# A change to a kernel

A Trainium2 kernel in raw Bass. Each change is traced through the code before it is run; then its result is given, and at the end why.

## The kernel

This version passes the check below. Parts that the changes do not touch are left out, as marked.

~~~python
from contextlib import ExitStack
import concourse.bass as bass
from concourse import mybir
ALU = mybir.AluOpType
ACT = mybir.ActivationFunctionType
AX = mybir.AxisListType
F32 = mybir.dt.float32
F32R = mybir.dt.float32r
BF16 = mybir.dt.bfloat16
I32 = mybir.dt.int32
U8 = mybir.dt.uint8
P = 128
# ... lines 13 to 15 left out
LEAK = 0.01
def since(eng, sem, count):
    if isinstance(count, int) and count <= 0:
        return
    eng.wait_ge(sem, count)
def quads(eng, n, body):
    for s in range(4):
        body(0, s)
    with eng.Fori(1, n // 4 - 1) as i:
        for s in range(4):
            body(i, s)
    for s in range(4):
        body(n // 4 - 1, s)
# ... lines 29 to 33 left out
def moe_attention(nc, x, cond, fside, mask, wt, wg, w_gate, w_up, w_down, sw_gate, sw_up, sw_down,
                  g_in, null_bias, wq, wkv, wo, g_out, out):
    NB, S, H = x.shape
    E, _, M = w_gate.shape
    G = cond.shape[1]
    SM = sw_gate.shape[1]
    KC = H // P
    MC = M // P
    NT = NB * S
# ... lines 43 to 48 stand in the diff
    ys_dram = nc.dram_tensor("ys_dram", (NSLOT * P, H), F32, kind="Internal").ap()
    base = (nc.sbuf_base + 31) // 32 * 32
    end = nc.sbuf_usable_end
    ctx = ExitStack()
# ... lines 53 to 56 left out
    def sb(where, name, shape, dt):
        size = {F32: 4, F32R: 4, I32: 4, BF16: 2, U8: 1}[dt]
        for d in shape[1:]:
            size *= d
        t = nc.alloc_sbuf_tensor_at(name, shape, dt, offset=cursor[where][1])
        cursor[where][1] += (size + 31) // 32 * 32
        assert cursor[where][1] <= end, (name, cursor[where][1] - end)
        return t
    EXPERT_BYTES = E * (KC * 2 * M + MC * H) * 4
    WORK_BYTES, ROUTE_BYTES = 44 * 1024, 14 * 1024 + 512
    SHARED_BYTES = 2 * (KC * 2 * SM + SM // P * H) * 4
# ... lines 68 to 75 left out
    region("attn_b", cursor["work"][0])
    region("attn_c", cursor["route"][0])
    wgu = sb("experts", "wgu", [P, E, KC, 2 * M], F32)
    wdn = sb("experts", "wdn", [P, E, MC, H], F32)
    raw = [sb("stage", f"raw{j}", [P, KC, SM], F32) for j in range(3)]
    sh_w = [[sb("shared", f"sw{j}{half}", [P, KC, SM], F32R) for half in "hl"] for j in range(3)]
    xb = sb("work", "xb", [P, 4, H], F32)
    xT0 = sb("work", "xT0", [P, 2, KC, P], F32)
    region("prep", cursor["work"][1])
    xTh = sb("work", "xTh", [P, 2, KC, P], F32R)
    xTl = sb("work", "xTl", [P, 2, KC, P], F32R)
    act_h = sb("work", "act_h", [P, 2, SM], F32)
    hTh = sb("work", "hTh", [P, KC, P], F32R)
    hTl = sb("work", "hTl", [P, KC, P], F32R)
    prep_end = cursor["work"][1]
# ... lines 91 to 96 stand in the diff
    ones_f = sb("route", "ones_f", [NB, P], F32)
    tok = sb("tiny", "tok", [P, NB], F32)
    rank8 = sb("route", "rank8", [P, E], F32)
# ... lines 100 to 102 left out
    wt_row = sb("route", "wt_row", [E, H], F32)
    wg_row = sb("route", "wg_row", [E, G], F32)
    cond_row = sb("route", "cond_row", [NB, G], F32)
    wtT = sb("route", "wtT", [P, KC, E], F32)
    wgT = sb("route", "wgT", [G, E], F32)
    condT = sb("route", "condT", [G, NB], F32)
    glog = sb("route", "glog", [NB, E], F32)
    gdiag = sb("route", "gdiag", [NB, NB, E], F32)
    r = {k: sb("route", "r_" + k, [P, NB, E], F32) for k in ("logit", "oh1", "oh2", "a", "b")}
    picks = sb("route", "picks", [P, NB, E], BF16)
    c = {k: sb("tiny", "c_" + k, [P, NB], F32) for k in ("max1", "max2", "t", "sum", "w1", "w2", "p")}
# ... lines 114 to 116 left out
    pos = sb("tiny", "pos", [P, NB, 2], I32)
    e_of_slot = sb("tiny", "e_of_slot", [P, 4 + NSLOT], I32)
    cur_pos = sb("tiny", "cur_pos", [P, 4, 2], I32)
    cur_tok = sb("tiny", "cur_tok", [P, 4, 1], F32)
    id_row = sb("tiny", "id_row", [NSLOT, P], F32)
    idx = sb("tiny", "idx", [P, NSLOT], I32)
    cur_idx = sb("tiny", "cur_idx", [P, 4, 1], I32)
    yb = mixb
    NH = null_bias.shape[0]
    D = G
# ... lines 127 to 173 left out
    spare = sb("tiny", "spare", [1, 6], F32)
    cur_y = sb("tiny", "cur_y", [P, 4, 2], I32)
    assert cursor["attn_c"][1] <= cursor["tiny"][0] and cursor["prep"][1] <= prep_end
    x1_dram = nc.dram_tensor("x1_dram", (NT, H), F32, kind="Internal").ap()
    ps = [ctx.enter_context(nc.psum_tensor(f"bank{j}", [P, 512], F32)) for j in range(8)]
    T_, H_, L_, D_ = ps[0], ps[1], ps[2], ps[3]
    GB, UB = ps[4:6], ps[6:8]
    names = {}
    def sem(name):
        names[name] = ctx.enter_context(nc.semaphore(name))
        return names[name]
    consts = sem("consts_written")
    small_in = sem("small_inputs_in")
    raw_in = [sem(f"shared_raw_in{j}") for j in range(3)]
    sh_hi, sh_lo = sem("shared_high_split"), sem("shared_low_split")
# ... lines 189 to 201 stand in the diff
    sg, lk, hd = sem("gate_scaled"), sem("leaky_done"), sem("hidden_done")
# ... lines 203 to 209 stand in the diff
    eht, ehc, edn, eyc = sem("e_h_turned"), sem("e_hT_copied"), sem("e_down_done"), sem("e_y_copied")
    ys_out = [sem(f"ys_stored{s}") for s in range(2)]
    N_FILLS, N_CONST = 5, 11
# ... lines 213 to 238 left out
    ORDER = (("x", "v", "k", "q0", "q1", "p0"), ("x", "v", "q2", "q3", "p0"))
    def event(i, s, what):
# ... lines 241 to 243 left out
        done = [(t, w) for t in range(4) for w in ORDER[t % 2] if 4 * i + t + ahead.get(w, 2) < NB]
# ... lines 245 to 247 left out
    def wait_apart(eng, sem, count, word):
        eng.wait_ge(sem, count)
        eng.memset(spare[:, word:word + 1], 0.0)
    N_ASMALL = 7
    def attention_sync(sp):
# ... lines 253 to 255 left out
        sp.dma_start(gout[:], g_out.rearrange("(a h) -> a h", a=1).to_broadcast([P, H])).then_inc(wo_in, 16)
        def load_mix(i, s):
# ... lines 258 to 262 left out
            sp.dma_start(x1[:, par, :], mix_dram[bass.ts(b, P), :]).then_inc(z_in[par], 16)
        def store_x1(i, s):
# ... lines 265 to 268 left out
            sp.dma_start(x1_dram[bass.ts(b, P), :], x1[:, par, :]).then_inc(x1_out[par], 16)
        def load_resid(i, s):
# ... lines 271 to 273 left out
            sp.dma_start(resid[:, par, :], x1_dram[bass.ts(b, P), :]).then_inc(rb_in[par], 16)
        def store_out(i, s):
# ... lines 276 to 279 left out
            sp.dma_start(out[bass.ds(b, 1)].rearrange("a s h -> (a s) h"), ob[:, par, :]).then_inc(o_out[par], 16)
# ... lines 281 to 299 left out
    def attention_gpsimd(pl):
        pl.wait_ge(bias_in, 16)
        pl.affine_select(out=bias[:], in_=bias[:], compare_op=ALU.is_ge, fill=NEG, base=0,
                         pattern=[[0, NH], [-1, P]], channel_multiplier=1).then_inc(a_const, 1)
        pl.memset(half_neg[:], -0.5).then_inc(a_const, 1)
        pl.memset(eps[:], EPS).then_inc(a_const, 1)
        pl.tensor_copy(ident_b[:], ident[:]).then_inc(a_const, 1)
# ... lines 307 to 312 left out
        pl.drain()
# ... lines 314 to 317 left out
        def gather(i, s):
# ... lines 319 to 328 left out
            if not (isinstance(i, int) and i == 0):
                pl.tensor_copy(cur_y[:, s, :], pos[:, bass.ds(b, 1), :].rearrange("p a b -> p (a b)"))
                pl.drain()
            for k, y in enumerate((y1, y2)):
                pl.indirect_dma_start(y[:, par, :], None, ys_dram,
                                      bass.IndirectOffsetOnAxis(ap=cur_y[:, s, k:k + 1], axis=0)).then_inc(y_in[par], 16)
        def scale_in(i, s):
# ... lines 336 to 339 left out
            pl.tensor_tensor(ln["ve"][:], ln["mv"][:, 1:2], eps[:], ALU.add).then_inc(ln_ve, 1)
            pl.wait_ge(ln_ve, b + 1)
            pl.tensor_tensor(ln["rs"][:], ln["ve"][:], half_neg[:], ALU.pow).then_inc(ln_rs, 1)
        def normal(i, s, hf):
# ... lines 344 to 346 left out
            pl.tensor_tensor(prob[:, hs, :], prob[:, hs, :],
                             a16["rs"][:, hs].unsqueeze(2).to_broadcast([P, NH // 2, P]), ALU.mult).then_inc(norm_ok, 1)
        def finish(i, s):
# ... lines 350 to 353 left out
            pl.tensor_tensor(fl["ve"][:], fl["mv"][:, 1:2], eps[:], ALU.add).then_inc(f_ve, 1)
# ... lines 355 to 357 left out
            pl.tensor_tensor(ob[:, par, :], ob[:, par, :], gout[:], ALU.mult).then_inc(f_g, 1)
            pl.wait_ge(f_g, b + 1)
            pl.wait_ge(rb_in[par], 8 * (b - par) + 16)
            pl.tensor_tensor(ob[:, par, :], ob[:, par, :], resid[:, par, :], ALU.add).then_inc(f_o, 1)
# ... lines 362 to 378 left out
    def wq_high(act, k):
        if k == 0:
            act.wait_ge(dd, NB)
        act.wait_ge(g8_ok, 1)
        act.wait_ge(wq_in[k % 2], 16 * (k // 2 + 1))
        act.activation(wqh[:, k, :], wq_raw[:, k % 2, :], ACT.Copy, scale=gin8[:, k:k + 1]).then_inc(wq_hi, 1)
# ... lines 385 to 388 left out
        act.activation(wkh[:, k, 3 * D:KW], wnull[:, k, :], ACT.Copy).then_inc(wk_hi, 1)
    def wq_low(dve, k):
        if k == 0:
            dve.wait_ge(a_small, 16 * N_ASMALL)
            dve.wait_ge(dd, NB)
            dve.tensor_scalar(gin8[:], gin[:], float(D) ** -0.5, None, ALU.mult).then_inc(g8_ok, 1)
# ... lines 395 to 397 left out
            dve.tensor_scalar(mneg[0:NB, :], mask_in[:].bitcast(U8), -1.0, -NEG, ALU.add, ALU.mult).then_inc(g8_ok, 1)
# ... lines 399 to 404 left out
        dve.scalar_tensor_tensor(null_tmp[:].rearrange("p (h d) -> p h d", d=D),
                                 wq_raw[:, k % 2, :].rearrange("p (h d) -> p h d", d=D), gin8[:, k:k + 1],
                                 nkb[:].unsqueeze(1).to_broadcast([P, NH, D]), ALU.mult, ALU.mult).then_inc(null_s, 1)
        dve.wait_ge(null_s, 2 * k + 1)
        dve.tensor_reduce(wnull[:, k, :], null_tmp[:].rearrange("p (h d) -> p h d", d=D), AX.X, ALU.add).then_inc(null_s, 1)
        dve.wait_ge(wq_hi, k + 1)
        dve.scalar_tensor_tensor(wql[:, k, :], wq_raw[:, k % 2, :], gin8[:, k:k + 1], wqh[:, k, :].bitcast(F32),
                                 ALU.mult, ALU.subtract).then_inc(wq_lo, 1)
# ... lines 413 to 419 left out
        dve.tensor_tensor(wkl[:, k, 3 * D:KW], wnull[:, k, :], wkh[:, k, 3 * D:KW].bitcast(F32),
                          ALU.subtract).then_inc(wk_lo, 1)
    SB = ps[0:4]
    OB = ps[4:6]
# ... lines 424 to 428 left out
    def evacuate(eng, kind):
        mine, done = (pj_hi, pj) if kind == "h" else (pj_lo, pj_hi)
        def bank(m, par):
            eng.wait_ge(done, m + 1)
            return AB[par]
        def x(i, s, m, par):
# ... lines 435 to 437 left out
            halves(eng, kind, xnh[:, q, :, cols], xnl[:, q, :, cols], src).then_inc(mine, 1)
# ... lines 439 to 456 left out
        def p0(i, s, m, par):
            halves(eng, kind, p0Th[:], p0Tl[:], bank(m, par)[:, 0:P]).then_inc(mine, 1)
        return x, v, k, q, p0
    def attention_scalar(act):
# ... lines 461 to 463 left out
        def exps(i, s, hf):
# ... lines 465 to 470 left out
            act.activation(a16["p0"][:, hs], a16["shift"][:, hs], ACT.Exp).then_inc(exp_d, 1)
        def pv(i, s):
# ... lines 473 to 475 left out
            for m in range(2):
# ... lines 477 to 480 left out
                act.activation(oTh[:, cs, :], OB[m][:].rearrange("p (c n) -> p c n", c=QC // 2), ACT.Copy).then_inc(pv_hi, 1)
        def turned(i, s):
            b = 4 * i + s
            for n in range(4):
                act.wait_ge(pt_d, 4 * b + n + 1)
                since(act, pv_d, 2 * b)
                act.activation(pTh[:, 4 * n:4 * n + 4, :], SB[n][:].rearrange("p (h n) -> p h n", h=4), ACT.Copy).then_inc(pt_hi, 1)
        def split_wo(n):
# ... lines 489 to 492 left out
            act.activation(woh[:, cs, :], wo_raw[:, cs, :], ACT.Copy).then_inc(wo_hi, 1)
        first(x, v, k, q, split_wo)
        act.wait_ge(nvw_done, 1)
        act.activation(woxh[0:NH, :], SB[0][0:NH, :], ACT.Copy).then_inc(wox_hi, 1)
# ... lines 497 to 533 left out
    def attention_vector(dve):
        dve.wait_ge(edn, NSLOT)
        x, v, k, q, p0 = evacuate(dve, "l")
        def norm_in(i, s):
# ... lines 538 to 542 left out
            dve.scalar_tensor_tensor(x1[:, par, :], y1[:, par, :], c["w1"][:, bass.ds(b, 1)], x1[:, par, :],
                                     ALU.mult, ALU.add).then_inc(ln_s, 1)
            dve.wait_ge(ln_s, 4 * b + 1)
            dve.scalar_tensor_tensor(x1[:, par, :], y2[:, par, :], c["w2"][:, bass.ds(b, 1)], x1[:, par, :],
                                     ALU.mult, ALU.add).then_inc(ln_s, 1)
# ... lines 548 to 551 left out
        def norm_apply(i, s):
# ... lines 553 to 556 left out
            dve.tensor_scalar(y1[:, par, :], x1[:, par, :], ln["mv"][:, 0:1], ln["rs"][:, 0:1],
                              ALU.subtract, ALU.mult).then_inc(xn_ok, 1)
        def scores(i, s, hf):
# ... lines 560 to 570 left out
            dve.scalar_tensor_tensor(a16["negm"][:, hs], a16["max"][:, hs], -1.0, nln[:, s, hs],
                                     ALU.mult, ALU.min).then_inc(neg_ok, 1)
            dve.wait_ge(neg_ok, 2 * b + hf + 1)
            dve.tensor_tensor(a16["shift"][:, hs], a16["negm"][:, hs], nln[:, s, hs], ALU.subtract).then_inc(shift_ok, 1)
        def sums(i, s, hf):
# ... lines 576 to 578 left out
            dve.tensor_tensor(a16["tot"][:, hs], a16["sum"][:, hs], a16["p0"][:, hs], ALU.add).then_inc(tot_ok, 1)
# ... lines 580 to 582 left out
            dve.tensor_tensor(p0pad[:, hs], a16["p0"][:, hs], a16["rs"][:, hs], ALU.mult).then_inc(p0_ok, 1)
# ... lines 584 to 600 left out
        def out_norm(i, s):
# ... lines 602 to 606 left out
            dve.tensor_scalar(ob[:, par, :], OB[0][:], fl["mv"][:, 0:1], fl["rs"][:, 0:1],
                              ALU.subtract, ALU.mult).then_inc(f_n, 1)
# ... lines 609 to 617 left out
        def between(n):
            if n < 4:
                (norm_apply if n % 2 else norm_in)(0, 2 + n // 2)
            if n >= 3:
                dve.wait_ge(wo_hi, n - 2)
                cs = slice(2 * (n - 3), 2 * (n - 2))
                dve.tensor_tensor(wol[:, cs, :], wo_raw[:, cs, :], woh[:, cs, :].bitcast(F32),
                                  ALU.subtract).then_inc(wo_lo, 1)
        first(x, v, k, q, between)
        dve.wait_ge(wox_hi, 1)
        dve.tensor_tensor(woxl[0:NH, :], SB[0][0:NH, :], woxh[0:NH, :].bitcast(F32), ALU.subtract).then_inc(wox_lo, 1)
# ... lines 629 to 650 left out
    def attention_tensor(pe):
# ... lines 652 to 654 left out
        def x(i, s, m, par):
# ... lines 656 to 658 left out
            for kk in range(KC):
                mm = pe.transpose(dst[:, kk * P:(kk + 1) * P], y1[:, j, kk * P:(kk + 1) * P], ident[:])
            mm.then_inc(pj, 1)
        def v(i, s, m, par):
            q_, cols = (s // 2) % 2, slice((s % 2) * P, (s % 2 + 1) * P)
            dst = bank(m, par)
            pe.wait_ge(pj_lo, m - 1 if isinstance(m, int) and m < FIRST else m)
            for kk in range(KC):
                mm = split3(pe, dst[:, 0:D + NH], (xnh[:, q_, kk, cols], xnl[:, q_, kk, cols]),
                            (wkh[:, kk, 2 * D:KW], wkl[:, kk, 2 * D:KW]), kk == 0, kk == KC - 1)
            mm.then_inc(pj, 1)
        def columns(dst, w, q_):
            for kk in range(KC):
                mm = split3(pe, dst, (w[0][:, kk, :], w[1][:, kk, :]), (xnh[:, q_, kk, :], xnl[:, q_, kk, :]),
# ... lines 673 to 677 left out
        def q(i, s, m, par, cc):
            dst = bank(m, par)
            for j in range(2):
                cols = slice((2 * cc + j) * P, (2 * cc + j + 1) * P)
                mm = columns(dst[:, j * 2 * P:(j + 1) * 2 * P], (wqh[:, :, cols], wql[:, :, cols]), (s // 2) % 2)
            mm.then_inc(pj, 1)
        def scores(i, s):
# ... lines 685 to 692 left out
            for n in range(4):
# ... lines 694 to 696 left out
                for cc in (2 * n, 2 * n + 1):
                    mm = split3(pe, SB[n][:, (cc % 2) * 2 * P:(cc % 2 + 1) * 2 * P],
# ... lines 699 to 701 left out
                mm.then_inc(sim_d, 1)
        def turn_probs(i, s):
            b = 4 * i + s
            for n in range(4):
                if n % 2 == 0:
                    pe.wait_ge(norm_ok, 2 * b + n // 2 + 1)
                for h in range(4 * n, 4 * n + 4):
                    mm = pe.transpose(SB[n][:, (h % 4) * P:(h % 4 + 1) * P], prob[:, h, :], ident[:])
                mm.then_inc(pt_d, 1)
# ... lines 711 to 713 left out
            pe.transpose(dst[:, 0:P], p0pad[:], ident[:]).then_inc(pj, 1)
        def pv(i, s):
# ... lines 716 to 718 left out
            for m in range(2):
# ... lines 720 to 723 left out
                for j in range(2):
                    hs = slice(8 * m + j, 8 * m + 8, 2)
                    mm = split3(pe, OB[m][:], (vzh[:, s, 2 * j:2 * j + 2, :].rearrange("p a d -> p (a d)"),
                                               vzl[:, s, 2 * j:2 * j + 2, :].rearrange("p a d -> p (a d)")),
                                (pTh[:, hs, :], pTl[:, hs, :]), j == 0, j == 1)
                mm.then_inc(pv_d, 1)
# ... lines 730 to 747 left out
        for cc in range(QC):
            mm = pe.matmul(SB[0][0:NH, :], nvsel[:, cc * NH:(cc + 1) * NH], wo_raw[:, cc, :],
                           start=(cc == 0), stop=(cc == QC - 1))
        mm.then_inc(nvw_done, 1)
# ... lines 752 to 755 left out
            projections(i, s, "vkq", v=v, k=k, q=q)
            out_projection(*at(i, s, -1))
            turn_probs(i, s)
# ... lines 759 to 764 stand in the diff
        pl.memset(below[:], 1.0).then_inc(consts, 1)
        pl.memset(ones_b[:], 1.0).then_inc(consts, 1)
        pl.memset(ones_f[:], 1.0).then_inc(consts, 1)
        pl.memset(zeros[:], 0.0).then_inc(consts, 1)
        pl.wait_ge(consts, N_FILLS)
        pl.affine_select(out=ident[:], in_=ident[:], compare_op=ALU.not_equal, fill=1.0, base=0,
                         pattern=[[-1, P]], channel_multiplier=1).then_inc(consts, 1)
        pl.affine_select(out=below[:], in_=below[:], compare_op=ALU.is_gt, fill=0.0, base=0,
                         pattern=[[1, P]], channel_multiplier=-1).then_inc(consts, 1)
        exact = dict(allow_small_or_imprecise_dtypes=True)
        pl.iota(tok[:], pattern=[[P, NB]], base=0, channel_multiplier=1, **exact).then_inc(consts, 1)
        pl.iota(rank8[:], pattern=[[-1, E]], base=E, channel_multiplier=0, **exact).then_inc(consts, 1)
        pl.iota(steps128[:], pattern=[[P, MAXT - 1]], base=P, channel_multiplier=0, **exact).then_inc(consts, 1)
        pl.iota(slots[:], pattern=[[1, NSLOT]], base=0, channel_multiplier=0, **exact).then_inc(consts, 1)
# ... lines 779 to 789 stand in the diff
        quads(pl, NB, scatter)
# ... lines 791 to 801 stand in the diff
        attention_gpsimd(pl)
    @block.sync
    def _(sp):
# ... lines 805 to 830 stand in the diff
        with nc.allow_non_contiguous_dma(reason="columns of a few hundred elements"):
            sp.dma_start(gin[:], g_in.rearrange("(k p) -> p k", p=P)).then_inc(a_small, 16)
            for j in range(2):
# ... lines 834 to 840 left out
        def store_y(i, s):
            n = 4 * i + s
            sp.wait_ge(eyc, n + 1)
            sp.dma_start(ys_dram[bass.ts(n, P), :], yb[:, s % 2, :]).then_inc(ys_out[s % 2], 16)
        for s in range(4):
            store_y(0, s)
        for k in range(KC):
            with sp.Fori(1 + 4 * k, 5 + 4 * k) as i:
# ... lines 849 to 858 left out
            sp.wait_ge(ys_out[s], 16 * (NSLOT // 2))
        attention_sync(sp)
    @block.scalar
# ... lines 862 to 907 stand in the diff
            since(act, egu, n - 1)
            act.activation(xT0[:, par], T_[:].rearrange("p (k n) -> p k n", k=KC), ACT.Copy).then_inc(exc, 1)
        def step2(i, s):
            n, par = 4 * i + s, s % 2
            if not (isinstance(i, int) and n == NSLOT - 1):
# ... lines 913 to 915 left out
            act.activation(eact[:, par, :], GB[par][:, 0:M], ACT.Copy, scale=LEAK).then_inc(esg, 1)
            ycopy(n - 1, 1 - par)
        def ycopy(n, par):
            if isinstance(n, int) and n < 0:
                return
            since(act, edn, n + 1)
            if isinstance(n, int) and n < 2:
# ... lines 923 to 925 left out
            act.activation(yb[:, par, :], UB[par][:], ACT.Copy).then_inc(eyc, 1)
# ... lines 927 to 929 left out
        for k in range(KC):
            with act.Fori(1 + 4 * k, 5 + 4 * k) as i:
# ... lines 932 to 938 left out
    @block.vector
    def _(dve):
        dve.wait_ge(prep_t, 1)
# ... lines 942 to 958 stand in the diff
            count[0] += 1
            dve.wait_ge(route_v, count[0])
        def over_e(v):
            return v.unsqueeze(2).to_broadcast([P, NB, E])
        def over_t(v):
            return v.unsqueeze(1).to_broadcast([P, NB, E])
        logit, oh1, oh2, ta, tb = (r[k][:] for k in ("logit", "oh1", "oh2", "a", "b"))
        dve.wait_ge(consts, N_CONST)
        dve.wait_ge(prep_t, 2)
        link(dve.tensor_copy(glog[:], ps[1][0:NB, 0:E]))
        dve.tensor_tensor(gdiag[:], ident[0:NB, 0:NB].unsqueeze(2).to_broadcast([NB, NB, E]),
# ... lines 970 to 989 stand in the diff
            dve.tensor_tensor(xTl[:, par], T_[:].rearrange("p (k n) -> p k n", k=KC), xTh[:, par].bitcast(F32),
                              ALU.subtract).then_inc(xlo, 1)
        def hlow(n):
            if isinstance(n, int) and n < 0:
                return
            since(dve, hhi, n + 1)
            dve.tensor_tensor(hTl[:], H_[:].rearrange("p (k n) -> p k n", k=KC), hTh[:].bitcast(F32),
                              ALU.subtract).then_inc(hlo, 1)
        def leaky(n, par):
            since(dve, sg, n + 1)
            dve.tensor_tensor(act_h[:, par, :], act_h[:, par, :], GB[par][:], ALU.max).then_inc(lk, 1)
        def hidden(n, par):
            since(dve, ud, n + 1)
            since(dve, lk, n + 1)
            dve.tensor_tensor(act_h[:, par, :], act_h[:, par, :], UB[par][:], ALU.mult).then_inc(hd, 1)
        def mix(n, par, slot):
            if isinstance(n, int) and n < 0:
                return
            since(dve, dd, n + 1)
# ... lines 1009 to 1015 stand in the diff
            leaky(n, par)
# ... lines 1017 to 1023 stand in the diff
            link(dve.tensor_tensor(c["w2"][:], c["t"][:], c["sum"][:], ALU.mult))
            link(dve.scalar_tensor_tensor(c["p"][:], c["sum"][:], TINY, c["w2"][:], ALU.add, ALU.add))
# ... lines 1026 to 1031 stand in the diff
            zero_col = small["z"][:, 0:1].to_broadcast([P, NB])
            for e in range(E):
                step = dve.tensor_tensor_scan(tb[:, :, e], ta[:, :, e], zero_col, 0.0, ALU.add, ALU.add)
            link(step)
            link(dve.tensor_copy(small["n"][:], tb[:, NB - 1, :]))
            link(dve.tensor_tensor(many[:], small["n"][:].unsqueeze(2).to_broadcast([P, E, MAXT - 1]),
                                   steps128[:].unsqueeze(1).to_broadcast([P, E, MAXT - 1]), ALU.is_gt))
            link(dve.tensor_reduce(small["tiles"][:], many[:], AX.X, ALU.add))
            link(dve.tensor_scalar(small["tiles"][:], small["tiles"][:], 1.0, None, ALU.add))
# ... lines 1041 to 1046 stand in the diff
            for k, oh in enumerate((oh1, oh2)):
                link(dve.tensor_tensor(ta, tb, oh, ALU.mult))
                link(dve.tensor_reduce(c["t"][:], ta, AX.X, ALU.add))
                step = dve.tensor_copy(pos[:, :, k], c["t"][:])
                if k:
                    step.then_inc(pos_ok, 1)
                else:
                    link(step)
            link(dve.tensor_tensor(per_slot[:], slots[:].unsqueeze(2).to_broadcast([P, NSLOT, E - 1]),
                                   small["ends"][:, 0:E - 1].unsqueeze(1).to_broadcast([P, NSLOT, E - 1]), ALU.is_ge))
            link(dve.tensor_reduce(many_flat, per_slot[:], AX.X, ALU.add))
            dve.tensor_copy(e_of_slot[:, 4:], many_flat).then_inc(route_v, 1)
# ... lines 1059 to 1077 stand in the diff
        def ehcopy(n, par):
            if isinstance(n, int) and n < 0:
                return
            since(dve, eht, n + 1)
            since(dve, edn, n - 1)
            dve.tensor_copy(ehT[:, par], H_[:, 0:M].rearrange("p (k n) -> p k n", k=MC)).then_inc(ehc, 1)
        def step2(i, s):
# ... lines 1085 to 1087 left out
            dve.tensor_tensor(eact[:, par, :], eact[:, par, :], GB[par][:, 0:M], ALU.max).then_inc(elk, 1)
            since(dve, elk, n + 1)
            dve.tensor_tensor(eact[:, par, :], eact[:, par, :], GB[par][:, M:2 * M], ALU.mult).then_inc(ehd, 1)
        for s in range(4):
            step2(0, s)
        for k in range(KC):
            with dve.Fori(1 + 4 * k, 5 + 4 * k) as i:
# ... lines 1095 to 1102 left out
    def _(pe):
        pe.wait_ge(consts, N_CONST)
        pe.wait_ge(small_in, 16 * N_SMALL)
        for k in range(KC):
            pe.transpose(ps[0][:, k * E:(k + 1) * E], wt_row[:, k * P:(k + 1) * P], ident[0:E, 0:E])
# ... lines 1108 to 1149 stand in the diff
        def turn_h(n, par):
            if isinstance(n, int) and n < 0:
                return
            since(pe, hd, n + 1)
            since(pe, hlo, n)
            for k in range(KC):
                mm = pe.transpose(H_[:, k * P:(k + 1) * P], act_h[:, par, k * P:(k + 1) * P], ident[:])
            mm.then_inc(ht, 1)
        def project(bank, par, w):
            for k in range(KC):
                mm = split3(pe, bank[:], (xTh[:, par, k], xTl[:, par, k]), (w[0][:, k], w[1][:, k]),
                            k == 0, k == KC - 1)
            return mm
        def down(n):
            if isinstance(n, int) and n < 0:
                return
            since(pe, hlo, n + 1)
            since(pe, mixed, n)
            for k in range(KC):
# ... lines 1169 to 1204 stand in the diff
            since(pe, exc, n)
            for k in range(KC):
                mm = pe.transpose(T_[:, k * P:(k + 1) * P], xb[:, s, k * P:(k + 1) * P], ident[:])
            mm.then_inc(ext, 1)
        def eturn_h(n, par):
            if isinstance(n, int) and n < 0:
# ... lines 1211 to 1213 left out
            for k in range(MC):
                mm = pe.transpose(H_[:, k * P:(k + 1) * P], eact[:, par, k * P:(k + 1) * P], ident[:])
            mm.then_inc(eht, 1)
        def edown(n, par, e):
            if isinstance(n, int) and n < 0:
# ... lines 1219 to 1221 left out
            for k in range(MC):
                mm = pe.matmul(UB[par][:], ehT[:, par, k], wdn[:, bass.ds(e, 1), k, :].rearrange("p a n -> p (a n)"),
                               start=(k == 0), stop=(k == MC - 1))
            mm.then_inc(edn, 1)
        def expert(n):
            return pe.value_load(e_of_slot[0:1, bass.ds(4 + n, 1)], min_val=0, max_val=E - 1)
        def step2(i, s, e_prev):
            n, par = 4 * i + s, s % 2
            if not (isinstance(i, int) and n == NSLOT - 1):
                eturn(i + (s == 3), (s + 1) % 4)
            e = expert(n)
            if s == 0 and not (isinstance(i, int) and i == 0):
# ... lines 1234 to 1236 left out
            for k in range(KC):
                if k == KC // 2:
                    eturn_h(n - 1, 1 - par)
                mm = pe.matmul(GB[par][:], xT0[:, par, k], wgu[:, bass.ds(e, 1), k, :].rearrange("p a n -> p (a n)"),
                               start=(k == 0), stop=(k == KC - 1))
            mm.then_inc(egu, 1)
            edown(n - 1, 1 - par, e_prev)
# ... lines 1244 to 1253 stand in the diff
        quads(pe, NSLOT, body)
        edown_h = (NSLOT - 1) % 2
        eturn_h(NSLOT - 1, edown_h)
# ... lines 1257 to 1279 left out
~~~

## The check

Each version is built for the chip and then run in the instruction-level simulator with its race detector on. The run must end, and the outputs must be finite and agree with the reference within bounds. A version can fail by a data race, a semaphore race, a deadlock, NaN or inf, wrong values, a read of memory that it has not written, or a refusal by the build. The simulator fills memory that was never written with NaN and refuses most reads of bytes that still belong to an earlier tile. The race detector takes semaphore waits and drains, with what follows from them, as order. Queue order serves between TensorE's matmuls and transposes, except in the row-tile case below; on another engine it does not order a compute instruction's write after an earlier compute instruction's read, whatever the distance. It also counts as data races, when nothing orders them, two engines on one PSUM bank and 32-partition quadrant, reads included; two matmuls from different row tiles of one tiling mode into one bank and quadrant; and two Pool instructions in which different Q7 cores both read or both write the same 16 partitions, the cores being counted from each operand's start partition. A wait on an engine's compute instruction covers its earlier compute instructions. Most reads of SBUF or PSUM bytes last written under another tensor's name are refused, padding included.

## Change 1, to the kernel above

~~~diff
--- before.py
+++ after.py
@@ -43,6 +43,8 @@
     NSLOT = 2 * NT // P + E
     NSLOT = (NSLOT + 3) // 4 * 4
     MAXT = NT // P
+    EARLY = 12
+    AHEAD = NB - 2 * EARLY
     x_flat = x.rearrange("b s h -> (b s) h")
     mix_dram = nc.dram_tensor("mix_dram", (NT, H), F32, kind="Internal").ap()
     ids_dram = nc.dram_tensor("ids_dram", (NSLOT * P, 1), F32, kind="Internal").ap()
@@ -91,6 +93,7 @@
     mixb = sb("work", "mixb", [P, 2, H], F32)
     eact = sb("work", "eact", [P, 2, M], F32)
     ehT = sb("work", "ehT", [P, 2, MC, P], F32)
+    xe = sb("work", "xe", [P, 2, H], F32)
     ident = sb("tiny", "ident", [P, P], F32)
     below = sb("route", "below", [P, P], BF16)
     ones_b = sb("route", "ones_b", [P, P], BF16)
@@ -189,13 +192,13 @@
     prep_t, prep_c = sem("router_weights_turned"), sem("router_weights_copied")
     experts_in = sem("expert_weights_in")
     x_in = [sem(f"x_tile_in{s}") for s in range(4)]
-    t0, c0 = sem("p0_turned"), [sem("p0_copied_even"), sem("p0_copied_odd")]
-    lg = sem("p0_logits_done")
+    xe_in = [sem(f"late_tile_in{s}") for s in range(2)]
+    et, ec, elg = sem("late_turned"), sem("late_copied"), sem("late_logits_done")
+    raw_ok, lg = sem("early_xT_copied"), sem("early_logits_done")
     route_v, picks_ok, ranks_ok = sem("route_step"), sem("picks_ready"), sem("ranks_done")
     exp_ok, soft_ok = sem("route_exp_done"), sem("route_shift_ready")
     pos_ok = sem("positions_ready")
     ids_zero, ids_row_in, ids_T, idx_ok = sem("ids_cleared"), sem("ids_row_in"), sem("ids_turned"), sem("idx_ready")
-    scat_c = sem("scatter_columns_copied")
     scat = [sem(f"scattered{s}") for s in range(4)]
     xt, xhi, xlo = sem("x_turned"), sem("xT_high"), sem("xT_low")
     gd, ud, dd = sem("gate_done"), sem("up_done"), sem("down_done")
@@ -203,7 +206,6 @@
     ht, hhi, hlo = sem("h_turned"), sem("hT_high"), sem("hT_low")
     mixed = sem("mix_ready")
     mix_out = [sem(f"mix_stored{s}") for s in range(2)]
-    gath_c = sem("gather_column_copied")
     gath = [sem(f"gathered{s}") for s in range(4)]
     ext, exc = sem("e_x_turned"), sem("e_xT_copied")
     egu, esg, elk, ehd = sem("e_gate_up_done"), sem("e_gate_scaled"), sem("e_leaky_done"), sem("e_hidden_done")
@@ -759,6 +761,21 @@
         quads(pe, NB, slot)
         pv(NB // 4 - 1, 3)
         out_projection(NB // 4 - 1, 3)
+    def shared_steps(eng, step, after=lambda t: None):
+        for s in range(4):
+            step(0, s, True)
+        with eng.Fori(1, EARLY // 4) as i:
+            for s in range(4):
+                step(i, s, True)
+        for s in range(4):
+            step(EARLY // 4, s, False)
+            after(EARLY + s)
+        with eng.Fori(EARLY // 4 + 1, NB // 4 - 1) as i:
+            for s in range(4):
+                step(i, s, False)
+        for s in range(4):
+            step(NB // 4 - 1, s, False)
+            after(NB - 4 + s)
     @block.gpsimd
     def _(pl):
         pl.memset(ident[:], 0.0).then_inc(consts, 1)
@@ -779,11 +796,12 @@
         pl.wait_ge(pos_ok, 1)
         pl.wait_ge(ids_zero, 16)
         def scatter(i, s):
-            t = 4 * i + s
-            since(pl, scat[s], 32 * i)
-            pl.tensor_copy(cur_pos[:, s, :], pos[:, bass.ds(t, 1), :].rearrange("p a b -> p (a b)"))
-            pl.tensor_copy(cur_tok[:, s, :], tok[:, bass.ds(t, 1)]).then_inc(scat_c, 1)
-            pl.drain()
+            if s == 0:
+                for q in range(4):
+                    since(pl, scat[q], 32 * i)
+                pl.tensor_copy(cur_pos[:], pos[:, bass.ds(4 * i, 4), :])
+                pl.tensor_copy(cur_tok[:].rearrange("p a b -> p (a b)"), tok[:, bass.ds(4 * i, 4)])
+                pl.drain()
             for k in range(2):
                 pl.indirect_dma_start(ids_dram, bass.IndirectOffsetOnAxis(ap=cur_pos[:, s, k:k + 1], axis=0),
                                       cur_tok[:, s, :], None).then_inc(scat[s], 16)
@@ -791,11 +809,16 @@
         pl.wait_ge(idx_ok, 1)
         def gather(i, s):
             n = 4 * i + s
-            since(pl, ext, n - 3)
+            if s == 0:
+                for q in range(4):
+                    since(pl, gath[q], 16 * i)
+                pl.tensor_copy(cur_idx[:].rearrange("p a b -> p (a b)"), idx[:, bass.ds(n, 4)])
+                pl.drain()
+            if not (isinstance(n, int) and n < 4):
+                pl.wait_ge(ext, n - 3)
+                pl.tensor_tensor(spare[:, s:s + 1], ident[0:1, 0:1], ident[0:1, 0:1], ALU.mult)
             if isinstance(i, int) and i == 0:
-                pl.wait_ge(mixed, NB)
-            pl.tensor_copy(cur_idx[:, s, :], idx[:, bass.ds(n, 1)]).then_inc(gath_c, 1)
-            pl.drain()
+                pl.wait_ge(mixed, NB - 3 + s)
             pl.indirect_dma_start(xb[:, s, :], None, x_flat,
                                   bass.IndirectOffsetOnAxis(ap=cur_idx[:, s, :], axis=0)).then_inc(gath[s], 16)
         quads(pl, NSLOT, gather)
@@ -805,26 +828,36 @@
         sp.dma_start(wt_row[:], wt).then_inc(small_in, 16)
         sp.dma_start(wg_row[:], wg).then_inc(small_in, 16)
         sp.dma_start(cond_row[:], cond).then_inc(small_in, 16)
-        def load0(i, s):
-            since(sp, t0, 4 * i + s - 3)
-            sp.dma_start(xb[:, s, :], x[bass.ds(4 * i + s, 1)].rearrange("a s h -> (a s) h")).then_inc(x_in[s], 16)
-        quads(sp, NB, load0)
+        def load_late(m):
+            since(sp, et, m - 1)
+            sp.dma_start(xe[:, m % 2, :], x[EARLY + m]).then_inc(xe_in[m % 2], 16)
+        load_late(0)
+        load_late(1)
+        for s in range(4):
+            sp.dma_start(xb[:, s, :], x[s]).then_inc(x_in[s], 16)
+        for m in range(2, AHEAD + 2):
+            load_late(m)
         sp.wait_ge(consts, N_CONST)
         sp.dma_start(ids_dram.rearrange("(a b) o -> a (b o)", b=P), zeros[0:NSLOT, :]).then_inc(ids_zero, 16)
-        for s in range(4):
-            sp.wait_ge(t0, NB - 3 + s)
-            sp.dma_start(xb[:, s, :], x[s]).then_inc(x_in[s], 16)
         def store_mix(i, s):
             t = 4 * i + s
             sp.wait_ge(mixed, t + 1)
             sp.dma_start(mix_dram[bass.ts(t, P), :], mixb[:, s % 2, :]).then_inc(mix_out[s % 2], 16)
             if not (isinstance(i, int) and i == NB // 4 - 1):
                 sp.dma_start(xb[:, s, :], x[bass.ds(t + 4, 1)].rearrange("a s h -> (a s) h")).then_inc(x_in[s], 16)
-            elif s == 0:
+        for t in range(EARLY):
+            store_mix(t // 4, t % 4)
+            if AHEAD + 2 + t < NB - EARLY:
+                load_late(AHEAD + 2 + t)
+        with sp.Fori(EARLY // 4, NB // 4 - 1) as i:
+            for s in range(4):
+                store_mix(i, s)
+        for s in range(4):
+            store_mix(NB // 4 - 1, s)
+            if s == 0:
                 for q in range(4):
                     sp.wait_ge(scat[q], 2 * 16 * NB // 4)
                 sp.dma_start(id_row[:], ids_dram.rearrange("(a b) o -> a (b o)", b=P)).then_inc(ids_row_in, 16)
-        quads(sp, NB, store_mix)
         sp.wait_ge(idx_ok, 1)
         sp.wait_ge(dd, NB)
         sp.dma_start(bias[:], fside.rearrange("h i j -> i h j")).then_inc(bias_in, 16)
@@ -862,46 +895,55 @@
     def _(act):
         for j, w in enumerate((sw_gate, sw_up, sw_down)):
             act.dma_start(raw[j][:], w.rearrange("(k p) n -> p k n", p=P)).then_inc(raw_in[j], 16)
-        def copy0(i, s):
-            if s % 2:
-                return
-            t = 4 * i + s
-            since(act, t0, t + 1)
-            since(act, lg, t - 1)
-            act.activation(xT0[:, 0], ps[s % 2][:].rearrange("p (k n) -> p k n", k=KC), ACT.Copy).then_inc(c0[0], 1)
-        quads(act, NB, copy0)
-        for j in range(3):
-            act.wait_ge(raw_in[j], 16)
-            act.activation(sh_w[j][0][:], raw[j][:], ACT.Copy).then_inc(sh_hi, 1)
+        def late_copy(m):
+            act.wait_ge(et, m + 1)
+            since(act, elg, m)
+            act.activation(xT0[:, 1], T_[:].rearrange("p (k n) -> p k n", k=KC), ACT.Copy).then_inc(ec, 1)
+        for m in range(AHEAD):
+            late_copy(m)
+            if m % 2 and m // 2 < 3:
+                act.wait_ge(raw_in[m // 2], 16)
+                act.activation(sh_w[m // 2][0][:], raw[m // 2][:], ACT.Copy).then_inc(sh_hi, 1)
+        def xhigh(n, par):
+            since(act, xt, n + 1)
+            since(act, ud, n - 1)
+            act.activation(xTh[:, par], T_[:].rearrange("p (k n) -> p k n", k=KC), ACT.Copy).then_inc(xhi, 1)
+        def raw_copy(n):
+            since(act, xt, n + 1)
+            since(act, lg, n)
+            act.activation(xT0[:, 0], T_[:].rearrange("p (k n) -> p k n", k=KC), ACT.Copy).then_inc(raw_ok, 1)
+        def step1(i, s, early):
+            n, par = 4 * i + s, s % 2
+            last = isinstance(i, int) and n == NB - 1
+            if early:
+                raw_copy(n + 1)
+            if not last:
+                xhigh(n + 1, 1 - par)
+            since(act, gd, n + 1)
+            since(act, ht, n - 1)
+            act.activation(act_h[:, par, :], GB[par][:], ACT.Copy, scale=LEAK).then_inc(sg, 1)
+            if early:
+                late_copy(AHEAD + n)
+            hhigh(n - 1)
+        def hhigh(n):
+            if isinstance(n, int) and n < 0:
+                return
+            since(act, ht, n + 1)
+            since(act, dd, n)
+            act.activation(hTh[:], H_[:].rearrange("p (k n) -> p k n", k=KC), ACT.Copy).then_inc(hhi, 1)
+        def after1(t):
+            if t == EARLY + 2:
+                act.wait_ge(soft_ok, 1)
+                act.activation(r["a"][:], r["b"][:], ACT.Exp).then_inc(exp_ok, 1)
+                act.activation(c["t"][:], c["p"][:], ACT.Exp).then_inc(exp_ok, 1)
+        raw_copy(0)
+        xhigh(0, 0)
         act.wait_ge(sh_lo, 3)
         for e in range(E):
             for j, w in enumerate((w_gate, w_up)):
                 act.dma_start(wgu[:, e, :, j * M:(j + 1) * M], w[e].rearrange("(k p) m -> p k m", p=P)).then_inc(experts_in, 16)
             act.dma_start(wdn[:, e], w_down[e].rearrange("(k p) n -> p k n", p=P)).then_inc(experts_in, 16)
-        def xhigh(n, par):
-            since(act, xt, n + 1)
-            since(act, ud, n - 1)
-            act.activation(xTh[:, par], T_[:].rearrange("p (k n) -> p k n", k=KC), ACT.Copy).then_inc(xhi, 1)
-        def step1(i, s):
-            n, par = 4 * i + s, s % 2
-            last = isinstance(i, int) and n == NB - 1
-            if not last:
-                xhigh(n + 1, 1 - par)
-            since(act, gd, n + 1)
-            since(act, ht, n - 1)
-            act.activation(act_h[:, par, :], GB[par][:], ACT.Copy, scale=LEAK).then_inc(sg, 1)
-            hhigh(n - 1)
-        def hhigh(n):
-            if isinstance(n, int) and n < 0:
-                return
-            since(act, ht, n + 1)
-            since(act, dd, n)
-            act.activation(hTh[:], H_[:].rearrange("p (k n) -> p k n", k=KC), ACT.Copy).then_inc(hhi, 1)
-        act.wait_ge(soft_ok, 1)
-        act.activation(r["a"][:], r["b"][:], ACT.Exp).then_inc(exp_ok, 1)
-        act.activation(c["t"][:], c["p"][:], ACT.Exp).then_inc(exp_ok, 1)
-        xhigh(0, 0)
-        quads(act, NB, step1)
+        shared_steps(act, step1, after1)
         hhigh(NB - 1)
         def excopy(n, par):
             since(act, ext, n + 1)
@@ -942,17 +984,6 @@
         dve.tensor_copy(wtT[:], ps[0][:, 0:KC * E].rearrange("p (k e) -> p k e", k=KC)).then_inc(prep_c, 1)
         dve.tensor_copy(wgT[:], ps[1][0:G, 0:E]).then_inc(prep_c, 1)
         dve.tensor_copy(condT[:], ps[1][0:G, E:E + NB]).then_inc(prep_c, 1)
-        def copy0(i, s):
-            if s % 2 == 0:
-                return
-            t = 4 * i + s
-            since(dve, t0, t + 1)
-            since(dve, lg, t - 1)
-            dve.tensor_copy(xT0[:, 1], ps[s % 2][:].rearrange("p (k n) -> p k n", k=KC)).then_inc(c0[1], 1)
-        quads(dve, NB, copy0)
-        for j in range(3):
-            dve.wait_ge(sh_hi, j + 1)
-            dve.tensor_tensor(sh_w[j][1][:], raw[j][:], sh_w[j][0][:].bitcast(F32), ALU.subtract).then_inc(sh_lo, 1)
         count = [0]
         def link(ins):
             ins.then_inc(route_v, 1)
@@ -970,20 +1001,27 @@
                           glog[:].unsqueeze(1).to_broadcast([NB, NB, E]), ALU.mult).then_inc(prep_c, 1)
         dve.wait_ge(prep_t, 3)
         link(dve.tensor_copy(ta, ps[1][:, 0:NB * E].rearrange("p (t e) -> p t e", e=E)))
-        link(dve.tensor_tensor(tb, L_[:, 0:NB * E].rearrange("p (t e) -> p t e", e=E), ta, ALU.add))
-        link(dve.tensor_scalar(logit, tb, 0.5, None, ALU.mult))
+        for j in range(3):
+            dve.wait_ge(sh_hi, j + 1)
+            dve.tensor_tensor(sh_w[j][1][:], raw[j][:], sh_w[j][0][:].bitcast(F32), ALU.subtract).then_inc(sh_lo, 1)
         def first_of(onehot, values, top):
             link(dve.tensor_reduce(top, values, AX.X, ALU.max))
             link(dve.tensor_tensor(ta, values, over_e(top), ALU.is_equal))
             link(dve.tensor_tensor(ta, ta, over_t(rank8[:]), ALU.mult))
             link(dve.tensor_reduce(c["t"][:], ta, AX.X, ALU.max))
             link(dve.tensor_tensor(onehot, ta, over_e(c["t"][:]), ALU.is_equal))
-        first_of(oh1, logit, c["max1"][:])
-        link(dve.scalar_tensor_tensor(tb, oh1, -3.0e38, logit, ALU.mult, ALU.add))
-        first_of(oh2, tb, c["max2"][:])
-        dve.tensor_tensor(picks[:], oh1, oh2, ALU.add).then_inc(picks_ok, 1)
-        link(dve.tensor_tensor(tb, logit, over_e(c["max1"][:]), ALU.subtract))
-        dve.tensor_tensor(c["p"][:], c["max2"][:], c["max1"][:], ALU.subtract).then_inc(soft_ok, 1)
+        def first_pick():
+            dve.wait_ge(lg, EARLY)
+            dve.wait_ge(elg, NB - EARLY)
+            link(dve.tensor_tensor(tb, L_[:, 0:NB * E].rearrange("p (t e) -> p t e", e=E), ta, ALU.add))
+            link(dve.tensor_scalar(logit, tb, 0.5, None, ALU.mult))
+            first_of(oh1, logit, c["max1"][:])
+        def second_pick():
+            link(dve.scalar_tensor_tensor(tb, oh1, -3.0e38, logit, ALU.mult, ALU.add))
+            first_of(oh2, tb, c["max2"][:])
+            dve.tensor_tensor(picks[:], oh1, oh2, ALU.add).then_inc(picks_ok, 1)
+            link(dve.tensor_tensor(tb, logit, over_e(c["max1"][:]), ALU.subtract))
+            dve.tensor_tensor(c["p"][:], c["max2"][:], c["max1"][:], ALU.subtract).then_inc(soft_ok, 1)
         def xlow(n, par):
             since(dve, xhi, n + 1)
             since(dve, ud, n - 1)
@@ -1009,7 +1047,7 @@
             if not (isinstance(n, int) and n < 2):
                 dve.wait_ge(mix_out[par], 8 * (n - par))
             dve.tensor_tensor(mixb[:, par, :], xb[:, slot, :], D_[:], ALU.add).then_inc(mixed, 1)
-        def step1(i, s):
+        def step1(i, s, early):
             n, par = 4 * i + s, s % 2
             if not (isinstance(i, int) and n == NB - 1):
                 xlow(n + 1, 1 - par)
@@ -1017,7 +1055,7 @@
             hlow(n - 1)
             hidden(n, par)
             mix(n - 1, 1 - par, (s + 3) % 4)
-        def slots_of_tokens():
+        def weights_of_tokens():
             dve.wait_ge(exp_ok, 2)
             link(dve.tensor_reduce(c["sum"][:], ta, AX.X, ALU.add))
             link(dve.reciprocal(c["sum"][:], c["sum"][:]))
@@ -1026,6 +1064,7 @@
             link(dve.reciprocal(c["p"][:], c["p"][:]))
             link(dve.tensor_tensor(c["w1"][:], c["sum"][:], c["p"][:], ALU.mult))
             link(dve.tensor_tensor(c["w2"][:], c["w2"][:], c["p"][:], ALU.mult))
+        def expert_bases():
             dve.wait_ge(ranks_ok, 1)
             link(dve.tensor_copy(ta, L_[:, NB * E:2 * NB * E].rearrange("p (t e) -> p t e", e=E)))
             link(dve.memset(small["z"][:], 0.0))
@@ -1041,6 +1080,7 @@
             link(dve.tensor_tensor_scan(small["ends"][:], small["tiles"][:], small["z"][:], 0.0, ALU.add, ALU.add))
             link(dve.tensor_tensor(small["base"][:], small["ends"][:], small["tiles"][:], ALU.subtract))
             link(dve.tensor_scalar(small["base"][:], small["base"][:], float(P), None, ALU.mult))
+        def slots_of_tokens():
             link(dve.tensor_tensor(tb, tb, ta, ALU.subtract))
             link(dve.tensor_tensor(ta, tb, over_t(small["base"][:]), ALU.add))
             link(dve.tensor_tensor(tb, ta, L_[:, 0:NB * E].rearrange("p (t e) -> p t e", e=E), ALU.add))
@@ -1059,19 +1099,20 @@
             count[0] += 1
         many_flat = many[:].rearrange("p a b -> p (a b)")[:, 0:NSLOT]
         xlow(0, 0)
-        for s in range(2):
-            step1(0, s)
-        slots_of_tokens()
-        for s in range(2, 4):
-            step1(0, s)
-        with dve.Fori(1, NB // 4 - 1) as i:
-            for s in range(4):
-                step1(i, s)
-        for s in range(4):
-            step1(NB // 4 - 1, s)
-            if s == 2:
+        def after1(t):
+            if t == EARLY:
+                first_pick()
+            if t == EARLY + 1:
+                second_pick()
+            if t == EARLY + 2:
+                weights_of_tokens()
+                expert_bases()
+            if t == EARLY + 3:
+                slots_of_tokens()
+            if t == NB - 2:
                 dve.wait_ge(ids_T, 1)
                 dve.tensor_copy(idx[:], L_[:, 0:NSLOT]).then_inc(idx_ok, 1)
+        shared_steps(dve, step1, after1)
         hlow(NB - 1)
         mix(NB - 1, (NB - 1) % 2, 3)
         names["route_total"] = count[0]
@@ -1108,42 +1149,37 @@
         pe.transpose(ps[1][0:G, 0:E], wg_row[:], ident[0:E, 0:E])
         pe.transpose(ps[1][0:G, E:E + NB], cond_row[:], ident[0:NB, 0:NB]).then_inc(prep_t, 1)
         pe.wait_ge(prep_c, 3)
-        def turn0(i, s):
-            t = 4 * i + s
-            pe.wait_ge(x_in[s], 16 * (i + 1))
-            since(pe, c0[s % 2], 2 * i + s // 2)
+        def late_turn(m, par):
+            pe.wait_ge(xe_in[par], 8 * (m - par) + 16)
             for k in range(KC):
-                mm = pe.transpose(ps[s % 2][:, k * P:(k + 1) * P], xb[:, s, k * P:(k + 1) * P], ident[:])
-            mm.then_inc(t0, 1)
-        def logits0(i, s):
-            if isinstance(i, int) and i < 0:
-                return
-            t = 4 * i + s
-            pe.wait_ge(c0[s % 2], 2 * i + s // 2 + 1)
+                mm = pe.transpose(T_[:, k * P:(k + 1) * P], xe[:, par, k * P:(k + 1) * P], ident[:])
+            mm.then_inc(et, 1)
+        def logits(t, buf, done):
             o = L_[:, bass.ds(t * E, E)]
             for k in range(KC):
-                mm = pe.matmul(o, xT0[:, s % 2, k, :], wtT[:, k, :], start=(k == 0), stop=(k == KC - 1))
-            mm.then_inc(lg, 1)
-        def step0(i, s):
-            turn0(i, s)
-            if s:
-                logits0(i, s - 1)
-            else:
-                logits0(i - 1, 3)
-        quads(pe, NB, step0)
-        logits0(NB // 4 - 1, 3)
-        pe.wait_ge(c0[1], NB // 2)
-        pe.matmul(ps[1][0:NB, 0:E], condT[:], wgT[:], start=True, stop=True).then_inc(prep_t, 1)
-        pe.wait_ge(prep_c, 4)
-        pe.matmul(ps[1][:, 0:NB * E], ones_f[:], gdiag[:].rearrange("p t e -> p (t e)"),
-                  start=True, stop=True).then_inc(prep_t, 1)
+                mm = pe.matmul(o, xT0[:, buf, k, :], wtT[:, k, :], start=(k == 0), stop=(k == KC - 1))
+            mm.then_inc(done, 1)
+        for m in range(AHEAD):
+            since(pe, ec, m)
+            late_turn(m, m % 2)
+            if m == 0:
+                pe.matmul(H_[0:NB, 0:E], condT[:], wgT[:], start=True, stop=True).then_inc(prep_t, 1)
+            if m == 2:
+                pe.wait_ge(prep_c, 4)
+                pe.matmul(H_[:, 0:NB * E], ones_f[:], gdiag[:].rearrange("p t e -> p (t e)"),
+                          start=True, stop=True).then_inc(prep_t, 1)
+            pe.wait_ge(ec, m + 1)
+            logits(EARLY + m, 1, elg)
         pe.wait_ge(route_v, 2)
-        def turn(i, s):
+        def turn(i, s, early):
             n = 4 * i + s
-            pe.wait_ge(x_in[s], 16 * (NB // 4 + i + 1))
+            pe.wait_ge(x_in[s], 16 * (i + 1))
             since(pe, xlo, n)
-            if isinstance(n, int) and n == 0:
-                pe.wait_ge(c0[0], NB // 2)
+            if early:
+                since(pe, ec, AHEAD if isinstance(n, int) and n == 0 else AHEAD - 1 + n)
+            elif isinstance(n, int) and n == EARLY + 1:
+                pe.wait_ge(ec, NB - EARLY)
+                pe.wait_ge(raw_ok, EARLY + 1)
             for k in range(KC):
                 mm = pe.transpose(T_[:, k * P:(k + 1) * P], xb[:, s, k * P:(k + 1) * P], ident[:])
             mm.then_inc(xt, 1)
@@ -1169,36 +1205,39 @@
                 mm = split3(pe, D_[:], (hTh[:, k], hTl[:, k]), (sh_w[2][0][:, k], sh_w[2][1][:, k]),
                             k == 0, k == KC - 1)
             mm.then_inc(dd, 1)
-        def step1(i, s):
+        def step1(i, s, early):
             n, par = 4 * i + s, s % 2
+            if early:
+                since(pe, raw_ok, n + 1)
+                logits(n, 0, lg)
             if not (isinstance(i, int) and n == NB - 1):
-                turn(i + (s == 3), (s + 1) % 4)
+                turn(i + (s == 3), (s + 1) % 4, early)
             since(pe, xlo, n + 1)
             since(pe, lk, n - 1)
             project(GB[par], par, sh_w[0]).then_inc(gd, 1)
+            if early:
+                pe.wait_ge(xlo, n + 2)
+                pe.wait_ge(raw_ok, n + 2)
+                late_turn(AHEAD + n, par)
             turn_h(n - 1, 1 - par)
             since(pe, hd, n - 1)
             project(UB[par], par, sh_w[1]).then_inc(ud, 1)
+            if early:
+                pe.wait_ge(ec, AHEAD + n + 1)
+                logits(EARLY + AHEAD + n, 1, elg)
             down(n - 1)
-        pe.wait_ge(sh_lo, 3)
-        turn(0, 0)
-        for s in range(4):
-            step1(0, s)
-            if s == 0:
+        def after1(t):
+            if t == EARLY + 2:
                 pe.wait_ge(picks_ok, 1)
                 pe.matmul(L_[:, 0:NB * E], below[:], picks[:].rearrange("p t e -> p (t e)"), start=True, stop=True)
                 pe.matmul(L_[:, NB * E:2 * NB * E], ones_b[:], picks[:].rearrange("p t e -> p (t e)"),
                           start=True, stop=True).then_inc(ranks_ok, 1)
-        with pe.Fori(1, NB // 4 - 1) as i:
-            for s in range(4):
-                step1(i, s)
-        for s in range(4):
-            step1(NB // 4 - 1, s)
-            if s == 1:
+            if t == NB - 2:
                 pe.wait_ge(ids_row_in, 16)
                 pe.transpose(L_[:, 0:NSLOT], id_row[:], ident[0:NSLOT, 0:NSLOT]).then_inc(ids_T, 1)
-        turn_h(NB - 1, (NB - 1) % 2)
-        down(NB - 1)
+        turn(0, 0, True)
+        pe.wait_ge(sh_lo, 3)
+        shared_steps(pe, step1, after1)
         def eturn(i, s):
             n = 4 * i + s
             pe.wait_ge(gath[s], 16 * (i + 1))
@@ -1244,10 +1283,12 @@
             return e
         pe.wait_ge(experts_in, 16 * 3 * E)
         pe.wait_ge(route_v, names["route_total"])
-        since(pe, xlo, NB)
+        pe.wait_ge(xlo, NB)
+        eturn(0, 0)
+        turn_h(NB - 1, (NB - 1) % 2)
+        down(NB - 1)
         pe.wait_ge(hlo, NB)
         pe.wait_ge(hd, NB)
-        eturn(0, 0)
         held = [None]
         def body(i, s):
             held[0] = step2(i, s, held[0])
~~~

### Trace

1. Hunks in order.
 - `EARLY = 12`, `AHEAD = NB - 24`. New `xe` (work region).
 - New semaphores `xe_in`, `et`, `ec`, `elg`, `raw_ok`; `t0`, `c0`, `scat_c`, `gath_c` go.
 - `shared_steps` replaces `quads` for the shared phase.
 - Pool: `cur_pos`/`cur_tok`/`cur_idx` are copied four columns at once; gather waits `mixed` per slot and writes `spare`.
 - SP: `load_late` fills `xe`; x is loaded once into `xb`.
 - ACT: `late_copy` (T_ to xT0[1]), `raw_copy` (T_ to xT0[0]); the exps move to t = 14.
 - DVE: `copy0` removed, routing split over t = 12 to 15, idx at NB-2.
 - PE: `late_turn`, `logits`; prep matmuls into H_; the ranks move to t = 14, the ids transpose to NB-2; `eturn(0, 0)` moves before the last `turn_h`/`down`.

2. Sizes. `D_` and `T_` filled by KC*P columns give H = 512, KC = 4, SM = 512. `L_[:, NB * E:2 * NB * E]` must fit 512 columns; NB = 32, E = 8 fits exactly, so AHEAD = 8, NSLOT = 72. M is at most 256, from `GB[par][:, M:2 * M]`. Work bytes: xb 8192, xT0 4096, xTh 4096, xTl 4096, act_h 4096, hTh 2048, hTl 2048, mixb 4096, eact 2048, ehT 2048 make 36864; xe 4096 gives 40960, against 44*1024 = 45056. It fits.

3. Does every tile get its logits once? PE prologue m = 0..7 writes tiles 12..19. Step n = 0..11 writes tile n and tile 20+n, up to 31. Counts: lg 12, elg 20, and `first_pick` waits for exactly `EARLY` and `NB - EARLY` = 20. Each logits group is contiguous on PE, so one group's start flag cannot cut another group open.

4. T_ has three users; is each overwrite held? Prologue: `since(pe, ec, m)` precedes late_turn(m). turn(0) waits ec 8. Step 0: logits(0) waits raw_ok 1; turn(1) waits xlo 1 and ec 8; late_turn(8) waits xlo 2 and raw_ok 2, so raw_copy(1), xhigh(1) and xlow(1) are over. Step 1: turn(2) waits ec AHEAD-1+2 = 9, late_copy(8). Step 11: turn(12) waits ec 19, late_turn(19) waits xlo 13 and raw_ok 13. Step 12: turn(13) is a Python integer and meets `pe.wait_ge(ec, NB - EARLY)`. All overwrites are closed.

5. Do ACT and DVE read T_ together? ACT does raw_copy(n+1) and then xhigh(n+1); xlow waits xhi, which covers both. The next ACT read is late_copy(8+n), behind et, behind PE's `wait_ge(xlo, n + 2)`. They stay apart.

6. xT0 reuse. raw_copy(n) waits lg n (logits n-1), late_copy(m) waits elg m. raw_copy(12) waits lg 12, met by logits(11) before turn(12). The expert excopy follows ext, an inc behind every logits matmul on PE's queue, whose matmuls complete in program order.

7. Could an early step deadlock? PE step n: raw_ok n+1 (ACT in step n-1), turn, gate, then xlo n+2. That needs ACT raw_copy(n+1) (lg n+1, already issued), xhigh(n+1) with ud n, and DVE's first action of step n. DVE reaches step n after mix(n-2), which needs down(n-2) from PE step n-1. PE then waits ec 9+n: ACT must first do sg, needing gd n+1 and ht n-1, both earlier on PE. down(n-1) needs hlo n, from hhigh(n-1) behind late_copy. No cycle.

8. SP feed. Prologue loads late tiles 0..9; load_late(9) waits et 8, met by the PE prologue. Then t = 0..9 loads tiles 10..19. late_turn(10) in step 2 needs store_mix(0), hence mixed 1, which DVE reaches in step 1. late_turn(8+n) needs mixed n-1, from step n-1. xe[par] is rewritten after et m-1, that is, after late_turn(m-2), which had waited on the same semaphore's full count. `8 * (m - par) + 16` gives 16, 32 for m = 0, 2. xb tile t+4 is loaded after mixed t+1; turn waits 16*(i+1). The one-load-per-tile count agrees.

9. Prep matmuls in H_ (ps[1]). prep_c 3 covers the reads of the old transposes. DVE copies glog after prep_t 2, links it, then gdiag gives prep_c 4; PE writes H_ again only then. The ta copy is route_v 2, awaited before turn_h(0). ta holds the gate logits until `first_pick`; no line between writes it.

10. Weight split. sh_hi comes after m = 1, 3, 5, DVE subtracts, then PE and ACT wait sh_lo 3. ACT does raw_copy(0) and xhigh(0) first, and these need only turn(0), which PE issues before its own sh_lo wait. No circle. The expert loads still follow sh_lo 3.

11. Routing. first_pick after step 12, second_pick after 13 gives picks_ok and soft_ok. PE after step 14 writes ranks to L_; DVE's L_ reads ended before picks_ok. ACT's exps write ta and c["t"]; DVE touches ta again only after exp_ok 2. While DVE stands at ranks_ok, PE step 14 needs hlo 14 and mixed 13, both from DVE steps at or before 14. slots_of_tokens runs after step 15, reading L_ before any later write.

12. Ids tail. SP stores tile 28 on mixed 29 (DVE step 29), waits scat 256 = 8 blocks of 32, loads id_row. PE after step 30 transposes; DVE after step 30 waits ids_T. mix(30) needs the store of tile 28, issued before the scat wait; mix(31) comes after the loop. The L_ write follows pos_ok through scat and ids_row_in.

13. Scatter and gather. Before the four-column copy all four semaphores reach 32*i or 16*i, so earlier DMAs have read their offsets; a drain follows the copy. Shapes match: [P,4,2], [P,4], [P,4]. gather(0, s) waits mixed 29+s, the last reader of slot s, mix(28+s). Later ones wait ext n-3, eturn(n-4).

14. `pl.tensor_tensor(spare[:, s:s+1], ident..., ident...)`: operands are SBUF, one partition, F32. Rewrites of a word are a block apart with a drain between, and on the same core. `wait_apart` also writes `spare`; its callers are left out, so which words and engines meet is not printed. The printed DVE attention starts after edn NSLOT, which needs gather 71.

15. Moved `eturn(0, 0)`. It waits xlo 32 and gath[0]; gather 0 needs idx_ok and mixed 29 only, so down(31) coming later blocks nothing. gather(3) needs mixed 32, given by down(31), which needs only turn_h(31), hhigh and hlow. ACT runs hhigh(31) before excopy. hlo and hd NB waits still precede the expert bodies.

16. Forecast: no fault is found. The riskiest new access is the third sharing of T_ by late_turn, closed by `pe.wait_ge(xlo, n + 2)` with `raw_ok` and the ec counts of `turn`. What remains uncertain is the unseen `spare` callers.

Verdict before the run: it passes the check (chance of passing: 80 in 100).

### Result

The version passed the check.

## Why change 1 passed

A near version failed with a data race:

~~~text
PsumBankConflict: PSUM bank conflict (core 0): DVE READ(bank0) and the earlier Activation READ(bank0) both use PSUM bank 0, partitions 0-31, and nothing orders them: the earlier instruction is Activation instruction #16 and engine DVE is only synchronized with Activation instructions through #15.
Prior Instruction I-1549 : ACT Activation out=[dt.float32@xT0_61_set:[[1024, 128], [1, 512]]] in=[dt.float32@bank0_set:[[512, 128], [1, 512]], 0, 1, 0] func=ActivationFunctionType.Copy  update:S[early_xT_copied]++1
[cut]
~~~

From that version to this one:

~~~diff
--- before.py
+++ after.py
@@ -815,5 +815,7 @@
                 pl.tensor_copy(cur_idx[:].rearrange("p a b -> p (a b)"), idx[:, bass.ds(n, 4)])
                 pl.drain()
-            since(pl, ext, n - 3)
+            if not (isinstance(n, int) and n < 4):
+                pl.wait_ge(ext, n - 3)
+                pl.tensor_tensor(spare[:, s:s + 1], ident[0:1, 0:1], ident[0:1, 0:1], ALU.mult)
             if isinstance(i, int) and i == 0:
                 pl.wait_ge(mixed, NB - 3 + s)
@@ -908,4 +910,5 @@
             act.activation(xTh[:, par], T_[:].rearrange("p (k n) -> p k n", k=KC), ACT.Copy).then_inc(xhi, 1)
         def raw_copy(n):
+            since(act, xt, n + 1)
             since(act, lg, n)
             act.activation(xT0[:, 0], T_[:].rearrange("p (k n) -> p k n", k=KC), ACT.Copy).then_inc(raw_ok, 1)
@@ -913,8 +916,8 @@
             n, par = 4 * i + s, s % 2
             last = isinstance(i, int) and n == NB - 1
+            if early:
+                raw_copy(n + 1)
             if not last:
                 xhigh(n + 1, 1 - par)
-            if early:
-                raw_copy(n + 1)
             since(act, gd, n + 1)
             since(act, ht, n - 1)
@@ -934,6 +937,6 @@
                 act.activation(r["a"][:], r["b"][:], ACT.Exp).then_inc(exp_ok, 1)
                 act.activation(c["t"][:], c["p"][:], ACT.Exp).then_inc(exp_ok, 1)
+        raw_copy(0)
         xhigh(0, 0)
-        raw_copy(0)
         act.wait_ge(sh_lo, 3)
         for e in range(E):
~~~

The place easiest to break is bank 0, `T_`, which ACT now reads twice per early tile (`raw_copy`, `xhigh`) and DVE once (`xlow`). DVE's only wait on ACT there is `since(dve, xhi, n + 1)`. By the check's stated rule, a wait on an engine's compute instruction covers its earlier compute instructions, so with that wait alone `raw_copy(n + 1)` must stand before `xhigh(n + 1, 1 - par)`, and `raw_copy(0)` before `xhigh(0, 0)`. This version has both orders. Since `raw_copy` now comes first, it carries `since(act, xt, n + 1)` itself.

The near version put `raw_copy` second. `xlow` could then start after `xhi` while `raw_copy` still read the bank. The message fits: a DVE read and an ACT read of bank 0, the ACT one incrementing `early_xT_copied`, with DVE ordered only through ACT #15. With NB = 32 (inferred), 3 DMA starts, 8 late copies and 3 weight copies make 14, `xhigh(0, 0)` is #15 and `raw_copy(0)` #16. The message does not name the DVE instruction; it is likely `xlow(0, 0)`.

The deciding rule is the check's and the message's. The Trainium skill's PSUM page agrees: ScalarE and VectorE on one bank and quadrant collide, reads against reads included.

On a chip. No chip run of this version is shown, and a pass in the simulator leaves that open.

The trace in hindsight. The forecast was right. Step 5 decided it: "ACT does raw_copy(n+1) and then xhigh(n+1); xlow waits xhi, which covers both" is the order that the near version lacked. The trace's final choice of riskiest access, `late_turn` on the same bank, is a neighbouring hazard closed by another line. No step's conclusion is false, but step 15's "needs only" is incomplete: `down(31)` also waits `since(pe, mixed, n)`, that is mixed 31, which `mix(30)` gives in DVE step 31, so nothing blocks. Step 2's NB = 32, E = 8 and M rest on unprinted shapes; ACT #16 in the message agrees with AHEAD = 8. Step 14's doubt about the unseen `wait_apart` callers is settled by the pass for the simulator only.

To carry over. When a second ScalarE read of a PSUM bank is added beside one that VectorE already waits for, and that wait alone is to order VectorE after both, check that the second read is issued before the instruction whose semaphore VectorE waits on, and that it has its own wait on the producer if it now comes first.
